# A change to a kernel

A Trainium2 kernel in raw Bass. Each change is traced through the code before it is run; then its result is given, and at the end why.

## The inputs

From the reference program:

~~~python
kernel_name = 'mk_gnn_resnorm_d4_gnn_r32_0a8a3d'
~~~

The reference program's inputs, by name, type and shape:

~~~text
x: float32 [3125, 256]
src: int32 [50000]
dst: int32 [50000]
edge_attr_10: float32 [50000, 10]
edge_attr_4: float32 [50000, 4]
L0_gnn_w_in: float32 [256, 256]
L0_gnn_b_in: float32 [256]
L0_gnn_ln1_g: float32 [2, 256]
L0_gnn_ln1_b: float32 [2, 256]
L0_gnn_ln2_g: float32 [2, 256]
L0_gnn_ln2_b: float32 [2, 256]
L0_gnn_wq: float32 [2, 256, 256]
L0_gnn_bq: float32 [2, 256]
L0_gnn_wk: float32 [2, 256, 256]
L0_gnn_bk: float32 [2, 256]
L0_gnn_wv: float32 [2, 256, 256]
L0_gnn_bv: float32 [2, 256]
L0_gnn_wo: float32 [2, 256, 256]
L0_gnn_bo: float32 [2, 256]
L0_gnn_w1: float32 [2, 256, 1024]
L0_gnn_b1: float32 [2, 1024]
L0_gnn_w2: float32 [2, 1024, 256]
L0_gnn_b2: float32 [2, 256]
L1_gnn_W: float32 [256, 64]
L1_gnn_Wl: float32 [4, 64]
L1_gnn_Wr: float32 [4, 64]
L1_gnn_b: float32 [64]
L2_gnn_W1: float32 [256, 256]
L2_gnn_b1: float32 [256]
L2_gnn_W2: float32 [256, 256]
L2_gnn_b2: float32 [256]
L2_gnn_a: float32 [1]
L3_gnn_w_00_0: float32 [64, 64]
L3_gnn_w_11_0: float32 [64, 64]
L3_gnn_w_01_1: float32 [64, 64]
L3_gnn_w_10_1: float32 [64, 64]
L3_gnn_fc_w1: float32 [10, 64]
L3_gnn_fc_w2: float32 [64, 1]
~~~

## The kernel

This version passes the check below. Parts that the changes do not touch are left out, as marked.

~~~python
import numpy as np
import concourse.bass as bass
# ... lines 3 to 8 stand in the diff
NN = 3125
NE = 50000
W = 25
NP = W * 128
C = 391
T = 416
G = T // 4
SB = 26
L = SB * 128
# ... lines 18 to 20 left out
class Queue:
    def __init__(self, nc, eng, name):
        self.eng = eng
        self.sem = nc.alloc_semaphore("done_" + name)
        self.n = 0
        self.seen = {}
    def wait(self, *marks):
        for m in marks:
            if m is None:
                continue
            sem, v = m
            k = id(sem)
            if self.seen.get(k, 0) < v:
                self.eng.wait_ge(sem, v)
                self.seen[k] = v
    def mark(self, ins):
        ins.then_inc(self.sem, 1)
        self.n += 1
        return (self.sem, self.n)
class Slot:
    def __init__(self, nc, name):
        self.sem = nc.alloc_semaphore(name)
        self.n = 0
    def mark(self, ins):
        ins.then_inc(self.sem, 16)
        self.n += 16
        return (self.sem, self.n)
def program(nc, a, out, dbg=None, stop=99):
    v = Queue(nc, nc.vector, "dve")
    s = Queue(nc, nc.scalar, "act")
    p = Queue(nc, nc.tensor, "pe")
    g = Queue(nc, nc.gpsimd, "pool")
    y = Queue(nc, nc.sync, "sp")
    V, S, P, GP, SY = nc.vector, nc.scalar, nc.tensor, nc.gpsimd, nc.sync
# ... lines 55 to 65 stand in the diff
        ap = arena[:, o:o + n]
        if len(dims) == 1:
            return ap
        names = "abcd"[:len(dims)]
        return ap.rearrange("p (%s) -> p %s" % (" ".join(names), " ".join(names)),
                            **{names[i]: dims[i] for i in range(len(dims))})
    o_pa = take(T * 8)
    o_pb = take(T * 2)
    o_misc = take(4 * T + 1280)
    o_B = take(L + 8)
    o_S = take(T * 16)
    o_acc = take(W * 272)
# ... lines 78 to 87 stand in the diff
    mo = [o_misc]
    def misc(*dims, dt=F):
        ap = view(mo[0], *dims)
        mo[0] += int(np.prod(dims))
        assert mo[0] <= o_misc + 4 * T + 1280
        return ap if dt == F else ap.bitcast(dt)
    wd_i = misc(T, dt=I)
    ws_i = misc(T, dt=I)
    isrc = misc(T, dt=I)
    idst = misc(T, dt=I)
    ident = misc(128)
    iota = misc(128)
    ones = misc(128)
    tri = misc(128)
    sh_f = misc(128)
    sh_b = misc(128)
    g0 = misc(1)
    g1 = misc(1)
# ... lines 106 to 119 stand in the diff
    g.mark(GP.memset(ones, 1.0))
    g.mark(GP.memset(tri, 1.0))
    g.mark(GP.memset(sh_f, 0.0))
    g.mark(GP.memset(sh_b, 0.0))
    g.mark(GP.memset(g0, 0.0))
    m = g.mark(GP.memset(g1, 0.0))
    g.wait(m)
    def sel(t, base, mult, op, fill, pat=[[-1, 128]]):
        return g.mark(GP.affine_select(out=t, in_=t, compare_op=op, fill=fill, base=base,
                                       pattern=pat, channel_multiplier=mult))
    sel(ident, 0, 1, ALU.not_equal, 1.0)
# ... lines 131 to 135 left out
    m_i = g.mark(GP.iota(iota.bitcast(I), [[1, 128]], base=0, channel_multiplier=0))
    tstart = view(o_S, T)
    g.mark(GP.iota(tstart.bitcast(I), [[128, T]], base=0, channel_multiplier=0))
    m_i = g.mark(GP.iota(pcol.bitcast(I), [[0, 1]], base=0, channel_multiplier=1))
    v.wait(m_i)
# ... lines 141 to 146 stand in the diff
    OHB = view(big, 25, C)
    FS = view(big + 9776, 25, C)
    assert big + 2 * 9776 <= o_w
    kf = view(o_w, C)
# ... lines 151 to 154 left out
    PW = view(o_ring, C, 8)
# ... lines 156 to 167 left out
    if dbg is not None:
        v.wait(v.mark(V.memset(PB, 0.0)))
    m0 = v.mark(V.memset(srci, NP))
    m1 = v.mark(V.memset(dsti, NP))
    m2 = v.mark(V.memset(PW, 0.0))
    y.wait(m2)
    for (dst_t, nm) in ((srci, "src"), (dsti, "dst")):
        ldc.mark(SY.dma_start(dst_t[0:127, :], a[nm][0:127 * C].rearrange("(p c) -> p c", c=C)))
        ml = ldc.mark(SY.dma_start(dst_t[127:128, 0:NE - 127 * C],
# ... lines 177 to 180 left out
    ldc.mark(SY.dma_start(at4[0:127], a["edge_attr_4"][0:127 * C, :].rearrange("(p c) k -> p c k", c=C)))
    fc1 = view(o_B + 2400, 64)
    fc2 = view(o_B + 2470, 1)
    ldc.mark(SY.dma_start(fc1[0:10, :], a["L3_gnn_fc_w1"]))
    ldc.mark(SY.dma_start(fc2[0:64, :], a["L3_gnn_fc_w2"]))
    ldc.mark(SY.dma_start(a_bc, a["L2_gnn_a"].rearrange("(o k) -> o k", o=1).to_broadcast([128, 1])))
    m_ld = ldc.mark(SY.dma_start(at4[127:128, 0:NE - 127 * C, :],
                                 a["edge_attr_4"][127 * C:NE, :].rearrange("(o c) k -> o c k", o=1)))
    emb = [view(o_acc + i * 512, 512) for i in range(4)]
# ... lines 190 to 197 left out
    for i in range(NC4 + 1):
        if i < NC4:
# ... lines 200 to 211 left out
            m_silu[i] = s.mark(S.activation(hid[i % 2][0:64, 0:w4], bank[i % 2][0:64, 0:w4], ACT.Silu,
                                            scale=float(np.float32(1) / np.float32(np.sqrt(10.0)))))
# ... lines 214 to 228 left out
    m_pw = v.mark(V.tensor_tensor(PW[:, :, 2:6], at4, rr.unsqueeze(2).to_broadcast([128, C, 4]), ALU.mult))
    m_pw = v.mark(V.memset(PW[:, :, 7:8], 1.0))
    def buckets(field_int, nb, b0, dense_base, padded):
# ... lines 232 to 240 left out
        mc = v.mark(V.tensor_tensor(cnt[:, 1:nb], lastF[:, 1:nb], lastF[:, 0:nb - 1], ALU.subtract))
        p.wait(mc)
# ... lines 243 to 260 left out
        v.wait(v.mark(V.tensor_tensor(off[:, 1:nb], off[:, 1:nb], lastF[:, 0:nb - 1], ALU.subtract)))
        v.wait(v.mark(V.tensor_scalar(off[:, 0:nb], off[:, 0:nb], -1.0, None, ALU.add)))
        fb = FS[:, 0:nb, :]
        v.wait(v.mark(V.tensor_tensor(fb, fb, off[:, 0:nb].unsqueeze(2).to_broadcast([128, nb, C]), ALU.add)))
        v.wait(v.mark(V.tensor_tensor(fb, fb, OHB[:, 0:nb, :], ALU.mult)))
        v.wait(v.mark(V.tensor_reduce(t1, fb.rearrange("p b c -> p c b"), AX, ALU.add)))
# ... lines 267 to 270 left out
    def scatter(targets, rows, words, src_tile, m_pos, m_src):
        g.wait(m_pos, m_src)
        for c in range(C):
            k = c % KS
            if sct[k].n:
                g.wait((sct[k].sem, sct[k].n))
# ... lines 277 to 279 left out
        return [(sct[k].sem, sct[k].n) for k in range(KS)]
# ... lines 281 to 292 left out
    def reload(targets, ncol, words, dst, marks):
        y.wait(*marks)
        n = ncol * words
        parts = [view(o_acc + k * 3328, n) for k in range(KS)]
        y.wait((v.sem, v.n))
# ... lines 298 to 301 left out
        mm = v.mark(V.tensor_tensor(parts[2], parts[2], parts[3], ALU.add))
        v.wait(mm)
        mm = v.mark(V.tensor_tensor(dst, parts[0], parts[2], ALU.add))
# ... lines 305 to 313 left out
    def padded_rows():
# ... lines 315 to 319 left out
        v.wait(v.mark(V.scalar_tensor_tensor(posf, t1, float(T), posf, ALU.mult, ALU.add)))
        v.wait(v.mark(V.tensor_scalar(kf, kf, float(W), 1e6, ALU.is_ge, ALU.mult)))
        v.wait(v.mark(V.tensor_tensor(posf, posf, kf, ALU.add)))
        return v.mark(V.tensor_copy(posi, posf))
    def windows(wi):
        wide = view(o_acc, T, 24)
        v.wait(v.mark(V.tensor_tensor(wide, tstart.unsqueeze(2).to_broadcast([128, T, 24]),
                                      base[:, 1:25].unsqueeze(1).to_broadcast([128, T, 24]), ALU.is_ge)))
        v.wait(v.mark(V.tensor_reduce(wi, wide, AX, ALU.add)))
# ... lines 329 to 344 left out
    marks = scatter(tg1, R1, 8, PW, mpos, m_pw)
# ... lines 346 to 359 left out
    mm = reload(tg1, C, 8, PW.rearrange("p c k -> p (c k)"), marks)
# ... lines 361 to 372 left out
    v.wait(v.mark(V.tensor_scalar(T4[:, :, 3], T4[:, :, 2], -PADKEY, PADKEY, ALU.mult, ALU.add)))
    v.wait(v.mark(V.tensor_tensor(T4[:, :, 1], T4[:, :, 1], T4[:, :, 3], ALU.add)))
    v.wait(v.mark(V.scalar_tensor_tensor(PB[:, :, 1], wf_s, -128.0, T4[:, :, 1], ALU.mult, ALU.add)))
# ... lines 376 to 378 left out
    v.wait(v.mark(V.tensor_scalar(PA[:, :, 7], PA[:, :, 7], -PADKEY, PADKEY, ALU.mult, ALU.add)))
# ... lines 380 to 385 left out
    bank_rd = [None] * 8
    def to_scan(src, dst, m_src):
        p.wait(m_src)
        last = None
        for q in range(0, SB, 4):
            n = min(4, SB - q)
            bk = (q // 4) % 4
            p.wait(bank_rd[bk])
            for k in range(n):
                mm = P.matmul(bank[bk][:, k * 128:(k + 1) * 128],
                              src[:, (q + k) * 128:(q + k + 1) * 128],
                              ident, start=True, stop=True)
# ... lines 398 to 400 left out
    def from_scan(src, m_src, use):
        p.wait(m_src)
        for j in range(SB):
            bk = j % 4
            p.wait(bank_rd[bk])
            mt = p.mark(P.matmul(bank[bk][:, 0:128], src[:, j * 128:(j + 1) * 128], ident, start=True, stop=True))
# ... lines 407 to 415 left out
    v.wait(v.mark(V.tensor_scalar(B[:, 0:L], B[:, 0:L], NEG, None, ALU.mult)))
# ... lines 417 to 426 left out
    def put_flag(j, ps, mt):
        v.wait(mt)
# ... lines 429 to 438 left out
    p.wait((v.sem, v.n))
# ... lines 440 to 444 left out
    def segment_max(SP, FB, BB, m_in):
        v.wait(m_in)
        for back in (False, True):
            dst = BB if back else FB
            st = B[:, 1:L + 1][:, ::-1] if back else B[:, 0:L]
            sp = SP[:, ::-1] if back else SP
            dv = dst[:, ::-1] if back else dst
            v.wait(v.mark(V.tensor_tensor_scan(dv, st, sp, NEG, ALU.add, ALU.max)))
            end = dst[:, 0:1] if back else dst[:, L - 1:L]
            p.wait((v.sem, v.n))
# ... lines 455 to 469 left out
            p.wait((v.sem, v.n))
# ... lines 471 to 473 left out
            v.wait(v.mark(V.tensor_tensor_scan(dv, st, sp, ccol, ALU.add, ALU.max)))
# ... lines 475 to 478 left out
    def all_done(*qs):
        return [(q.sem, q.n) for q in qs]
    def fence(*qs):
        ms = all_done(v, s, p, g)
        for q in qs:
            q.wait(*[m for m in ms if m[0] is not q.sem or q is not p])
    def load_w(ap, src):
        return wl.mark(SY.dma_start(ap, src))
    MS = view(o_sm + 256 + 520, 2 * W)
    RS = view(o_sm + 256 + 580, W)
    EP = view(o_sm + 256 + 610, 1)
    m_ep = v.mark(V.memset(EP, 1e-5))
    ST = view(o_sm + 960, 6 * W)
    def ln_stats(X):
# ... lines 493 to 499 left out
        ms = s.mark(S.activation(RS, MS.rearrange("p (w k) -> p w k", k=2)[:, :, 1], ACT.Sqrt, bias=EP))
        v.wait(m, ms)
# ... lines 502 to 504 left out
    def normed(dst, src, w):
        return V.tensor_scalar(dst, src, MS[:, 2 * w:2 * w + 1], RS[:, w:w + 1], ALU.subtract, ALU.mult)
    XN = view(o_ring, 2, 256)
    XT = view(o_ring + 512, 2, 512)
    OUTB = view(o_ring + 1536, 2, 768)
    def transposed(n, get, after, gb=None):
        done = [None] * n
        cp = [None] * n
        def first(w):
            ap, m = get(w)
            p.wait(m, bank_rd[w % 2])
            for k in range(2):
                mm = P.matmul(bank[w % 2][:, k * 128:(k + 1) * 128], ap[:, k * 128:(k + 1) * 128], ident,
                              start=True, stop=True)
            mt = p.mark(mm)
            s.wait(mt)
            if w >= 2:
                s.wait(done[w - 2])
            for k in range(2):
                o = XT[:, w % 2, k * 128:(k + 1) * 128]
                i = bank[w % 2][:, k * 128:(k + 1) * 128]
                if gb is None:
                    cp[w] = s.mark(S.activation(o, i, ACT.Copy))
                else:
                    cp[w] = s.mark(S.activation(o, i, ACT.Identity, scale=gb[0][:, k:k + 1], bias=gb[1][:, k:k + 1]))
            bank_rd[w % 2] = cp[w]
            return mt
# ... lines 532 to 538 left out
    def proj(xt, wt, cols, bk):
        for k in range(2):
            mm = P.matmul(bank[bk][:, 0:cols], xt[:, k * 128:(k + 1) * 128], wt[:, k, :], start=(k == 0), stop=(k == 1))
        return mm
    def rows_bc(ap1, n):
        return ap1.rearrange("(o n) -> o n", o=1).to_broadcast([128, n])
    def kview(ap):
        return ap.rearrange("(k p) n -> p k n", p=128)
# ... lines 547 to 596 stand in the diff
        if k not in regs:
            regs[k] = [q.eng.alloc_register(f"w{j}_{len(regs)}") for j in range(4)]
# ... lines 599 to 605 stand in the diff
                v.wait(marks[k])
                if add.last:
                    v.wait(add.last)
                d = ACC[:, bass.ds(ws[k], 1), 0:width]
                add.last = v.mark(V.tensor_tensor(d, d, bank[bks[k]][:, 0:width].unsqueeze(1), ALU.add))
                bank_rd[bks[k]] = add.last
        add.last = None
        return add
# ... lines 614 to 620 stand in the diff
        y.wait(m)
        xs.mark(SY.dma_start(dst[:, 0:24, :], a["x"][0:3072, :].rearrange("(w p) f -> p w f", p=128)))
        return xs.mark(SY.dma_start(dst[0:NN - 3072, 24, :], a["x"][3072:NN, :]))
    if dbg is not None and stop == 0:
        dd = Slot(nc, "dbg")
        y.wait(*all_done(v, s, p))
        for nm, ap in (("PA", view(o_pa, T * 8)), ("PB", view(o_pb, T * 2)), ("B", view(o_B, L + 1)),
                       ("wd", wd_i.bitcast(F)), ("ws", ws_i.bitcast(F)), ("idst", idst.bitcast(F)), ("locd", locd)):
            m = dd.mark(SY.dma_start(dbg[nm], ap))
# ... lines 630 to 632 left out
    fence(y, v, s, p)
# ... lines 634 to 637 left out
    XX = view(o_acc, W, 256)
# ... lines 639 to 643 left out
        mm = p.mark(proj(xt, w_in, 256, 2 + w % 2))
# ... lines 645 to 647 left out
    transposed(W, lambda w: (XX[:, w, :], mx), aft)
# ... lines 649 to 653 left out
    wo = WM[:, 2320:2832].rearrange("p (k n) -> p k n", k=2)
    bo = WM[:, 2832:3088]
    w1 = WM[:, 0:2048].rearrange("p (k n) -> p k n", k=2)
    w2 = WM[:, 3328:5376].rearrange("p (k n) -> p k n", k=8)
# ... lines 658 to 663 stand in the diff
        load_w(wk, kview(a["L0_gnn_wk"][l]))
        load_w(wv, kview(a["L0_gnn_wv"][l]))
        load_w(bq, rows_bc(a["L0_gnn_bq"][l], 256))
        load_w(bk_, rows_bc(a["L0_gnn_bk"][l], 256))
# ... lines 668 to 684 left out
        def get(w):
            if w >= 2:
                v.wait(mts[w - 2])
            m = v.mark(normed(XN[:, w % 2, :], H[:, w, :], w))
            return XN[:, w % 2, :], m
        def aft(w, xt, m):
            o = OUTB[:, w % 2, :]
            p.wait(m)
            for k, (wt, bb) in enumerate(((wq, bq), (wk, bk_), (wv, bv))):
                bk = 2 + (3 * w + k) % 6
                p.wait(bank_rd[bk])
                mm = p.mark(proj(xt, wt, 256, bk))
                v.wait(mm)
                if k == 0:
# ... lines 699 to 708 stand in the diff
            st_out[w % 2] = tbs.mark(SY.dma_start(VT[w * 128:(w + 1) * 128, :], o[:, 512:768]))
            return mm
        if l == 0:
            tbl = [Slot(nc, "tb0"), Slot(nc, "tb1")]
        n_t, n_d = {}, {}
        done = [None] * W
        cp = [None] * W
        for w in range(W + 1):
            if w < W:
                ap, m = get(w)
                p.wait(m, bank_rd[w % 2])
                for k in range(2):
                    mm = P.matmul(bank[w % 2][:, k * 128:(k + 1) * 128], ap[:, k * 128:(k + 1) * 128], ident,
# ... lines 722 to 726 left out
                for k in range(2):
                    cp[w] = s.mark(S.activation(XT[:, w % 2, k * 128:(k + 1) * 128],
                                                bank[w % 2][:, k * 128:(k + 1) * 128], ACT.Identity,
                                                scale=gb[:, 0, k:k + 1], bias=gb[:, 1, k:k + 1]))
                bank_rd[w % 2] = cp[w]
            if w >= 1:
# ... lines 733 to 759 stand in the diff
        SPs, FB, BB = view(o_acc, L), view(o_acc + L, L), view(o_q, L)
        mm = to_scan(view(o_q, L), SPs, mm)
        v.wait(*all_done(p))
        mm = segment_max(SPs, FB, BB, mm)
        def put_m(j, ps, mt):
            v.wait(mt)
            d = SC.rearrange("p (b j) k -> p j b k", j=SB)[:, j]
            pv = ps.rearrange("p (b h) -> p b h", h=8)
            v.mark(V.tensor_tensor(d[:, :, 0:8], d[:, :, 0:8], pv, ALU.subtract))
            return v.mark(V.tensor_tensor(d[:, :, 8:16], d[:, :, 8:16], pv, ALU.subtract))
        from_scan(FB, mm, put_m)
        s.wait(bank_rd[0], bank_rd[1], bank_rd[2], bank_rd[3])
        me = s.mark(S.activation(SC, SC, ACT.Exp))
        v.wait(me)
# ... lines 774 to 805 stand in the diff
        AG = XN
        rz = view(o_sm + 1112, 8)
        lv = {}
        def ldv(w):
            if w >= 4:
                y.wait(cons[w - 4])
            lv[w] = vb_s[w % 4].mark(SY.dma_start(VB[:, w % 4, :], VT[w * 128:(w + 1) * 128, :]))
# ... lines 813 to 817 left out
        done = [None] * W
        cp = [None] * W
        for w in range(W + 1):
            if w < W:
                if w + 3 < W:
# ... lines 823 to 828 left out
                v.mark(V.tensor_tensor(rz, ACC[:, w, 256:264], ACC[:, w, 264:272], ALU.add))
                ma = v.mark(V.tensor_tensor(ag.rearrange(hd, d=32), VB[:, w % 4, :].rearrange(hd, d=32),
                                            ACC[:, w, 264:272].unsqueeze(2).to_broadcast([128, 8, 32]), ALU.mult))
                cons[w] = ma
                v.wait(ma)
                v.mark(V.tensor_tensor(ag, ag, ACC[:, w, 0:256], ALU.add))
                v.wait(v.mark(V.tensor_scalar(rz, rz, 1e-30, None, ALU.max)))
                v.wait(v.mark(V.reciprocal(rz, rz)))
                m = v.mark(V.tensor_tensor(ag.rearrange(hd, d=32), ag.rearrange(hd, d=32),
                                           rz.unsqueeze(2).to_broadcast([128, 8, 32]), ALU.mult))
                v.wait(m)
                p.wait(m, bank_rd[w % 2])
                for k in range(2):
                    mm = P.matmul(bank[w % 2][:, k * 128:(k + 1) * 128], ag[:, k * 128:(k + 1) * 128], ident,
# ... lines 843 to 848 left out
            if w >= 1:
# ... lines 850 to 854 left out
                v.wait((v.sem, v.n))
                bank_rd[2 + u % 2] = v.mark(V.tensor_tensor(H[:, u, :], H[:, u, :], bank[2 + u % 2][:, 0:256], ALU.add))
        v.wait((v.sem, v.n))
# ... lines 858 to 862 left out
        HT = view(o_acc + 2048, 8, 512)
# ... lines 864 to 866 left out
        for gr in range(7):
            ws_ = list(range(gr * 4, min(gr * 4 + 4, W)))
            n = len(ws_) * 128
            for w in ws_:
# ... lines 871 to 873 left out
                bk = w % 2
                p.wait(m, bank_rd[bk])
# ... lines 876 to 880 left out
                for k in range(2):
                    mc = s.mark(S.activation(XT4[:, gr % 2, k, (w % 4) * 128:(w % 4) * 128 + 128],
                                             bank[bk][:, k * 128:(k + 1) * 128], ACT.Identity,
                                             scale=gb[:, 2, k:k + 1], bias=gb[:, 3, k:k + 1]))
                bank_rd[bk] = mc
            p.wait(mc)
            mh = []
            for j in range(8):
                bk = 2 + j % 4
                p.wait(bank_rd[bk])
# ... lines 891 to 894 left out
                mc = s.mark(S.activation(HT[:, j, 0:n], bank[bk][:, 0:n], ACT.Gelu, bias=b1c[:, j:j + 1]))
                bank_rd[bk] = mc
                mh.append(mc)
            for w in ws_:
                bk = 6 + w % 2
                p.wait(bank_rd[bk])
# ... lines 901 to 908 left out
        v.wait((v.sem, v.n))
# ... lines 910 to 921 left out
    def dump(ap, m):
        dd = Slot(nc, "dbgx")
        y.wait(*all_done(v, s, p), m)
        y.wait(dd.mark(SY.dma_start(dbg["H"].rearrange("(w p) f -> p w f", p=128), ap)))
# ... lines 926 to 928 left out
    fence(y, s, p, v)
# ... lines 930 to 939 left out
    EL = view(o_q, W, 4)
    X1 = view(o_q + 128, 4, 72)
    X1c = view(o_q + 512, 4, 128)
    mz = v.mark(V.memset(X1, 0.0))
    st4 = [Slot(nc, f"x1s{k}") for k in range(4)]
    st_m = [None] * 4
    m_h = (v.sem, v.n)
    x1t_rd = {}
    def aft(w, xt, m):
# ... lines 949 to 951 left out
        for k in range(2):
            mm = P.matmul(bkk[0:64, 128:256], W1_[:, k, :], xt[:, k * 128:(k + 1) * 128], start=(k == 0), stop=(k == 1))
        mm = p.mark(mm)
# ... lines 955 to 957 left out
        mc = s.mark(S.activation(X1c[0:64, w % 4, :], bkk[0:64, 128:256], ACT.Copy))
        p.wait(mc, bank_rd[4 + w % 2])
        x1t_rd[w] = p.mark(P.matmul(bank[4 + w % 2][:, 0:8], X1c[0:64, w % 4, :], wlr[0:64, :], start=True, stop=True))
        v.wait(mz, st_m[w % 4], x1t_rd[w])
        bank_rd[2 + w % 2] = v.mark(V.tensor_copy(X1[:, w % 4, 0:64], bkk[:, 0:64]))
        v.mark(V.tensor_copy(X1[:, w % 4, 64:68], bank[4 + w % 2][:, 4:8]))
        bank_rd[4 + w % 2] = v.mark(V.tensor_copy(EL[:, w, :], bank[4 + w % 2][:, 0:4]))
        y.wait(bank_rd[4 + w % 2])
        st_m[w % 4] = st4[w % 4].mark(SY.dma_start(X1T[w * 128:(w + 1) * 128, :], X1[:, w % 4, :]))
        return mm
    transposed(W, lambda w: (H[:, w, :], m_h), aft)
    v.wait(v.mark(V.memset(ACC, 0.0)))
# ... lines 970 to 1021 stand in the diff
    rs4 = view(o_sm + 1112, 4)
    ex_m = {}
    for w in range(W):
        t = TA[:, w % 4, :]
        v.wait(v.mark(V.tensor_scalar(rs4, ACC[:, w, 256:260], 1e-12, None, ALU.max)))
        v.wait(v.mark(V.reciprocal(rs4, rs4)))
        av = ACC[:, w, 0:256].rearrange(hd, d=64)
        v.wait(v.mark(V.tensor_tensor(av, av, rs4.unsqueeze(2).to_broadcast([128, 4, 64]), ALU.mult)))
        v.wait(v.mark(V.tensor_tensor(av, av, b_1.unsqueeze(1).to_broadcast([128, 4, 64]), ALU.add)))
        m = v.mark(V.tensor_scalar(t, ACC[:, w, 0:256], 0.0, None, ALU.min))
        s.wait(m)
        me = s.mark(S.activation(t, t, ACT.Exp))
        v.mark(V.scalar_tensor_tensor(H[:, w, :], ACC[:, w, 0:256], 0.0, H[:, w, :], ALU.max, ALU.add))
        v.wait(me, (v.sem, v.n))
        v.mark(V.scalar_tensor_tensor(H[:, w, :], t, -1.0, H[:, w, :], ALU.add, ALU.add))
    v.wait((v.sem, v.n))
    norm_all(H)
    if dbg is not None and stop == 2:
        dump(H, None)
        return
    fence(y, s, p, v)
    WA = WM[:, 0:512].rearrange("p (k n) -> p k n", k=2)
    WB = WM[:, 512:1024].rearrange("p (k n) -> p k n", k=2)
    b1_, b2_ = WM[:, 1024:1280], WM[:, 1280:1536]
    load_w(WA, kview(a["L2_gnn_W1"]))
    load_w(WB, kview(a["L2_gnn_W2"]))
    load_w(b1_, rows_bc(a["L2_gnn_b1"], 256))
# ... lines 1049 to 1065 stand in the diff
        transposed(W, lambda w: (src[:, w, :], m_h), aft)
    def hop(table, idx, loc, wi):
        v.wait(v.mark(V.memset(ACC, 0.0)))
# ... lines 1069 to 1090 stand in the diff
        v.wait(v.mark(V.tensor_tensor(ACC[:, :, 0:256], ACC[:, :, 0:256],
                                      ACC[:, :, 256:257].to_broadcast([128, W, 256]), ALU.mult)))
    def prelu(dst, src, tmp):
        v.wait(v.mark(V.tensor_scalar(tmp, src, 0.0, a_bc, ALU.min, ALU.mult)))
        v.wait(v.mark(V.scalar_tensor_tensor(dst, src, 0.0, tmp, ALU.max, ALU.add)))
# ... lines 1096 to 1103 stand in the diff
        v.wait(v.mark(V.tensor_tensor(HX, ACC[:, :, 0:256], bb.unsqueeze(1).to_broadcast([128, W, 256]), ALU.add)))
        if r == 1:
            v.wait(v.mark(V.tensor_tensor(HX, HX, H, ALU.add)))
        prelu(HX, HX, view(o_q, W, 256))
    v.wait(v.mark(V.tensor_tensor(H, H, HX, ALU.add)))
    norm_all(H)
    if dbg is not None and stop == 3:
        dump(H, None)
        return
    fence(y, s, p, v)
# ... lines 1114 to 1120 left out
    mw3 = v.mark(V.tensor_scalar(W1c[0:64, 64:128], W1c[0:64, 64:128], float(1.0 / np.sqrt(3.0)), None, ALU.mult))
    p.wait(m_w, mw3)
    XT3 = view(o_ring, 2, 512)
# ... lines 1124 to 1128 left out
    for w in range(W + 1):
        if w < W:
            p.wait((v.sem, v.n) if w == 0 else None, bank_rd[w % 2])
            for k in range(4):
                src = H[:, w, 0:64] if k == 0 else H[:, w, 64:256].rearrange("p (i m) -> p m i", m=3)[:, k - 1]
                mm = P.matmul(bank[w % 2][0:64, k * 128:(k + 1) * 128], src, ident, start=True, stop=True)
            s.wait(p.mark(mm), x_rd.get(w - 2))
            cp[w] = bank_rd[w % 2] = s.mark(S.activation(XT3[0:64, w % 2, :], bank[w % 2][0:64, :], ACT.Copy))
        if w >= 1:
            u = w - 1
            bk = 2 + u % 2
            p.wait(cp[u], bank_rd[bk])
            for k in range(4):
                mm = P.matmul(bank[bk][:, k * 128:(k + 1) * 128], XT3[0:64, u % 2, k * 128:(k + 1) * 128],
# ... lines 1143 to 1145 left out
            bank_rd[bk] = v.mark(V.tensor_copy(YB[:, u % 4, :], bank[bk][:, :]))
            y.wait(bank_rd[bk])
            y_m[u % 4] = yss[u % 4].mark(SY.dma_start(YT[u * 128:(u + 1) * 128, :], YB[:, u % 4, :]))
    v.wait(v.mark(V.memset(ACC, 0.0)))
    fence(p, s, v, g)
    g.wait(*y_m)
    add = accumulate(256, wd_i)
# ... lines 1153 to 1164 stand in the diff
            ma = s.mark(S.activation(MSG[:, j, k, :].rearrange("p (m o) -> p m o", m=4), r[:, :, 0, :], ACT.Copy,
                                     scale=cc[:, 0:1]))
            c3 = cc[:, 1:4].unsqueeze(2).to_broadcast([128, 3, 64])
# ... lines 1168 to 1174 stand in the diff
            p.wait(bank_rd[bks[k]])
            o_ = oh[:, k * 128:(k + 1) * 128]
            P.matmul(bank[bks[k]][:, 0:256], o_, MSG[:, j, k, :], start=True, stop=False, skip_group_check=True)
            P.matmul(bank[bks[k]][:, 64:256], o_, T1[:, j, k, :], start=False, stop=False, skip_group_check=True)
            for m_ in range(3):
                mm = P.matmul(bank[bks[k]][:, 0:64], o_, T2[:, j, k, m_ * 64:(m_ + 1) * 64], start=False, stop=(m_ == 2),
# ... lines 1181 to 1192 stand in the diff
        hv = H[:, w, 64:256].rearrange("p (o m) -> p o m", m=3)
        v.mark(V.tensor_tensor(hv, hv, ACC[:, w, 64:256].rearrange("p (m o) -> p o m", m=3), ALU.add))
    v.wait((v.sem, v.n))
    m = norm_all(H)
    y.wait(m)
    fin = Slot(nc, "fin")
    fin.mark(SY.dma_start(out[0:3072, :].rearrange("(w p) f -> p w f", p=128), H[:, 0:24, :]))
    m = fin.mark(SY.dma_start(out[3072:NN, :], H[0:NN - 3072, 24, :]))
    y.wait(m)
def kernel(**inputs):
# ... lines 1203 to 1214 left out
    out = nc.dram_tensor("out_0", [NN, 256], F, kind="ExternalOutput").ap()
# ... lines 1216 to 1218 left out
~~~

## The check

Each version is built for the chip and then run in the instruction-level simulator with its race detector on. The run must end, and the outputs must be finite and agree with the reference within bounds. A version can fail by a data race, a semaphore race, a deadlock, NaN or inf, wrong values, a read of memory that it has not written, or a refusal by the build. The simulator fills memory that was never written with NaN and refuses most reads of bytes that still belong to an earlier tile. The race detector takes semaphore waits and drains, with what follows from them, as order. Queue order serves between TensorE's matmuls and transposes, except in the row-tile case below; on another engine it does not order a compute instruction's write after an earlier compute instruction's read, whatever the distance. It also counts as data races, when nothing orders them, two engines on one PSUM bank and 32-partition quadrant, reads included; two matmuls from different row tiles of one tiling mode into one bank and quadrant; and two Pool instructions in which different Q7 cores both read or both write the same 16 partitions, the cores being counted from each operand's start partition. A wait on an engine's compute instruction covers its earlier compute instructions. Most reads of SBUF or PSUM bytes last written under another tensor's name are refused, padding included.

## Change 1, to the kernel above

~~~diff
--- before.py
+++ after.py
@@ -3,6 +3,7 @@
 from concourse import mybir
 F = mybir.dt.float32
 I = mybir.dt.int32
+BF = mybir.dt.bfloat16
 ALU = mybir.AluOpType
 ACT = mybir.ActivationFunctionType
 AX = mybir.AxisListType.X
@@ -55,11 +56,11 @@
     def dram(name, shape, dt=F):
         return nc.dram_tensor(name, shape, dt, kind="Internal").ap()
     top = [0]
-    arena = nc.alloc_sbuf_tensor("arena", [128, 52600], F)
+    arena = nc.alloc_sbuf_tensor("arena", [128, 53200], F)
     def take(n):
         o = top[0]
         top[0] += (n + 7) // 8 * 8
-        assert top[0] <= 52600, top[0]
+        assert top[0] <= 53200, top[0]
         return o
     def view(o, *dims):
         n = int(np.prod(dims))
@@ -78,10 +79,10 @@
     o_h = take(W * 256)
     o_q = take(W * 264)
     o_w = take(5640)
-    o_ring = take(16 * 256)
-    o_wv = take(2 * 1024)
+    o_ring = take(16 * 260)
+    o_wv = take(2 * 4 * 272)
     o_oh = take(3 * 512)
-    o_oht = take(2 * 512)
+    o_oht = take(3 * 256)
     o_sm = take(1200)
     PA = view(o_pa, T, 8)
     PB = view(o_pb, T, 2)
@@ -106,14 +107,16 @@
     a_bc = misc(1)
     pcol = misc(1)
     locd = misc(T)
+    ident16 = misc(64, dt=BF)
     B = view(o_B, L + 1)
     SC = view(o_S, T, 16)
     ACC = view(o_acc, W, 272)
     H = view(o_h, W, 256)
     QT = view(o_q, W, 264)
-    WV = view(o_wv, 2, 1024)
+    WV = view(o_wv, 2, 4 * 272)
     OH = view(o_oh, 3, 512)
-    OHT = view(o_oht, 2, 512)
+    OHT = view(o_oht, 3, 256).bitcast(BF)
+    OHB16 = view(o_oh, 3, 512)[:, :, 0:256].bitcast(BF)
     bank = [nc.alloc_psum_tensor(f"bank{i}", [128, 512], F) for i in range(8)]
     pre = Slot(nc, "pre")
     m = g.mark(GP.memset(ident, 0.0))
@@ -141,6 +144,7 @@
     v.mark(V.tensor_copy(iota, iota.bitcast(I)))
     v.mark(V.tensor_copy(tstart, tstart.bitcast(I)))
     m_const = v.mark(V.tensor_copy(pcol, pcol.bitcast(I)))
+    v.mark(V.tensor_copy(ident16, ident))
     m_g = m_i
     o_key = take(0)
     big = o_acc
@@ -547,50 +551,62 @@
     def col(ap1, k):
         return ap1.rearrange("(k p) -> p k", p=128)
     gs = [Slot(nc, f"gs{i}") for i in range(16)]
-    def edge_loop(table, width, idx, loc, wi, ring_o, ngrp, stageB, expand, need_oht):
+    def edge_loop(table, width, idx, loc, ring_o, ngrp, stages, lag, transposed_oh, oh_at=None):
         ring = view(ring_o, ngrp, 4, width)
-        rd_rows = {}
-        rd_oh = {}
-        rd_oht = {}
-        mg, moh, moht = {}, {}, {}
+        noh = 3 if oh_at is None else 6
+        OH = view(o_oh if oh_at is None else oh_at, noh, 512)
+        st = [{"rows": ring[:, i % ngrp], "oh": OH[:, i % noh, :], "oht": OHT[:, i % 3, :]} for i in range(G)]
+        nst = len(stages)
         def gather(i):
+            d = st[i]
             if i >= ngrp:
-                g.wait(*rd_rows[i - ngrp])
-            ms = []
+                g.wait(*st[i - ngrp]["rows_read"])
+            d["g"] = []
             for k in range(4):
                 sl = (i % ngrp) * 4 + k
-                ms.append(gs[sl].mark(GP.indirect_dma_start(
+                d["g"].append(gs[sl].mark(GP.indirect_dma_start(
                     out=ring[:, i % ngrp, k, :], out_offset=None, in_=table,
                     in_offset=bass.IndirectOffsetOnAxis(ap=idx[:, 4 * i + k:4 * i + k + 1], axis=0))))
-            mg[i] = ms
         def onehot(i):
-            if i >= 3:
-                v.wait(*rd_oh[i - 3])
-            moh[i] = v.mark(V.tensor_tensor(
-                OH[:, i % 3, :].rearrange("p (k n) -> p k n", k=4),
+            d = st[i]
+            if i >= noh:
+                v.wait(*st[i - noh]["oh_read"])
+            o = (OHB16 if transposed_oh is True else OH)[:, i % noh, :]
+            d["moh"] = v.mark(V.tensor_tensor(
+                o.rearrange("p (k n) -> p k n", k=4),
                 loc[:, 4 * i:4 * i + 4].unsqueeze(2).to_broadcast([128, 4, 128]),
                 iota.unsqueeze(1).to_broadcast([128, 4, 128]), ALU.is_equal))
-            if need_oht:
-                p.wait(moh[i], bank_rd[i % 2])
-                for k in range(4):
-                    mm = P.matmul(bank[i % 2][:, k * 128:(k + 1) * 128], OH[:, i % 3, k * 128:(k + 1) * 128],
-                                  ident, start=True, stop=True)
-                mt = p.mark(mm)
-                s.wait(mt)
-                if i >= 2:
-                    s.wait(*rd_oht[i - 2])
-                moht[i] = bank_rd[i % 2] = s.mark(S.activation(OHT[:, i % 2, :], bank[i % 2][:, :], ACT.Copy))
-        ahead = ngrp - 1
-        for i in range(min(ahead, G)):
+        def transpose(i):
+            d = st[i]
+            p.wait(d["moh"], bank_rd[i % 2])
+            src, idn = (OHB16, ident16) if transposed_oh is True else (OH, ident)
+            for k in range(4):
+                mm = P.matmul(bank[i % 2][:, k * 128:(k + 1) * 128], src[:, i % noh, k * 128:(k + 1) * 128],
+                              idn, start=True, stop=True)
+            mt = p.mark(mm)
+            d["oh_read"] = [mt]
+            s.wait(mt)
+            if i >= 3:
+                s.wait(*st[i - 3]["oht_read"])
+            d["moht"] = bank_rd[i % 2] = s.mark(S.activation(OHT[:, i % 3, :], bank[i % 2][:, :], ACT.Copy))
+        for i in range(min(ngrp, G)):
             gather(i)
-        onehot(0)
-        for i in range(G):
-            if i + 1 < G:
-                onehot(i + 1)
-            a_, b_, c_ = stageB(i, ring[:, i % ngrp], OH[:, i % 3, :], OHT[:, i % 2, :], mg[i], moh[i], moht.get(i))
-            rd_rows[i], rd_oh[i], rd_oht[i] = a_, b_, c_
-            if i + ahead < G:
-                gather(i + ahead)
+        nx = 3 if transposed_oh else 1
+        for i in range(nx):
+            onehot(i)
+        if transposed_oh:
+            transpose(0)
+        for it in range(G + nst - 1):
+            if transposed_oh and it + 1 < G:
+                transpose(it + 1)
+            for k in range(nst):
+                if 0 <= it - k < G:
+                    stages[k](it - k, st[it - k])
+            if it + nx < G:
+                onehot(it + nx)
+            j = it - lag + ngrp
+            if ngrp <= j < G:
+                gather(j)
     regs = {}
     def win(q, wi, i):
         k = id(q)
@@ -599,7 +615,8 @@
         q.eng.reg_load(regs[k], wi[0:1, 4 * i:4 * i + 4])
         return [q.eng.snap(r, min_val=0, max_val=W - 1) for r in regs[k]]
     def accumulate(width, wi):
-        def add(i, marks, bks):
+        def add(i, d):
+            marks, bks = d["ms"], d["bks"]
             ws = win(v, wi, i)
             res = []
             for k in range(4):
@@ -614,7 +631,7 @@
     KT, VT = dram("KT", [NP, 256]), dram("VT", [NP, 256])
     X1T = dram("X1T", [NP, 72])
     XA = dram("XA", [NP, 256])
-    MT = [dram(f"MT{i}", [NP, 256]) for i in range(4)]
+    MT = [dram(f"MT{i}", [NP, 260]) for i in range(4)]
     YT = dram("YT", [NP, 512])
     def load_x(dst):
         m = v.mark(V.memset(dst[:, 24, :], 0.0))
@@ -658,6 +675,9 @@
     b1c = WM[:, 3088:3096]
     b2 = WM[:, 3096:3352 - 24] if False else WM[:, 5376:5632]
     scale = 1.0 / np.sqrt(32.0)
+    Q3 = view(o_q, W, 2, 132).bitcast(BF)
+    QL = view(o_acc, W, 132).bitcast(BF)
+    QW = view(o_wv, 264)
     for l in range(2):
         fence(y, v, s, p)
         load_w(wq, kview(a["L0_gnn_wq"][l]))
@@ -699,10 +719,15 @@
                     v.wait(st_out[w % 2])
                 bank_rd[bk] = v.mark(V.tensor_tensor(o[:, k * 256:(k + 1) * 256], bank[bk][:, 0:256], bb, ALU.add))
             v.wait(bank_rd[bk])
-            mq = v.mark(V.tensor_scalar(QT[:, w, 0:256], o[:, 0:256], float(scale), None, ALU.mult))
+            mq = v.mark(V.tensor_scalar(QW[:, 0:256], o[:, 0:256], float(scale), None, ALU.mult))
             v.wait(mq)
-            v.wait(v.mark(V.tensor_tensor(o[:, 0:256], QT[:, w, 0:256], o[:, 256:512], ALU.mult)))
-            ml = v.mark(V.tensor_reduce(QT[:, w, 256:264], o[:, 0:256].rearrange("p (h d) -> p h d", d=32), AX, ALU.add))
+            v.wait(v.mark(V.tensor_tensor(o[:, 0:256], QW[:, 0:256], o[:, 256:512], ALU.mult)))
+            ml = v.mark(V.tensor_reduce(QW[:, 256:264], o[:, 0:256].rearrange("p (h d) -> p h d", d=32), AX, ALU.add))
+            v.wait(ml)
+            v.wait(v.mark(V.tensor_copy(Q3[:, w, 0, :], QW)))
+            v.wait(v.mark(V.tensor_tensor(QW, QW, Q3[:, w, 0, :], ALU.subtract)))
+            v.wait(v.mark(V.tensor_copy(Q3[:, w, 1, :], QW)))
+            v.wait(v.mark(V.tensor_tensor(QL[:, w, :], QW, Q3[:, w, 1, :], ALU.subtract)))
             y.wait(ml)
             tbs = tbl[w % 2]
             tbs.mark(SY.dma_start(KT[w * 128:(w + 1) * 128, :], o[:, 256:512]))
@@ -733,27 +758,36 @@
                 done[w - 1] = aft(w - 1, XT[:, (w - 1) % 2, :], cp[w - 1])
         fence(v, s, p, g)
         g.wait(st_out[0], st_out[1])
-        rd_ps = {}
         WV4 = [WV[:, j, :].rearrange("p (k f) -> p k f", k=4) for j in range(2)]
-        def scores(i, rows, oh, oht, mg, moh, moht):
+        def expand(i, d):
             ws = win(p, wd_i, i)
-            ms = []
+            d["ms"] = []
+            d["bks"] = [2 + (4 * i + k) % 6 for k in range(4)]
             for k in range(4):
-                p.wait(moht, bank_rd[4 + k])
-                ms.append(p.mark(P.matmul(bank[4 + k][:, 0:264], oht[:, k * 128:(k + 1) * 128],
-                                          QT[:, bass.ds(ws[k], 1), :], start=True, stop=True)))
+                bk = d["bks"][k]
+                p.wait(d["moht"], bank_rd[bk])
+                lhs = d["oht"][:, k * 128:(k + 1) * 128]
+                P.matmul(bank[bk][:, 0:264], lhs, Q3[:, bass.ds(ws[k], 1), 0, :], start=True, stop=False)
+                P.matmul(bank[bk][:, 0:264], lhs, Q3[:, bass.ds(ws[k], 1), 1, :], start=False, stop=False)
+                d["ms"].append(p.mark(P.matmul(bank[bk][:, 0:264], lhs, QL[:, bass.ds(ws[k], 1), :],
+                                               start=False, stop=True)))
+            d["oht_read"] = [d["ms"][3]]
+        def scores(i, d):
             tmp = WV4[i % 2]
-            mv = []
             for k in range(4):
-                v.wait(ms[k], mg[k])
-                mv.append(v.mark(V.tensor_tensor(tmp[:, k, :], rows[:, k, :], bank[4 + k][:, 0:256], ALU.mult)))
-                s.wait(ms[k], mv[k])
-                bank_rd[4 + k] = s.mark(S.activation(SC[:, 4 * i + k, 8:16], bank[4 + k][:, 256:264], ACT.Copy))
-            v.wait(mv[3])
+                bk = d["bks"][k]
+                v.wait(d["ms"][k], d["g"][k])
+                mv = v.mark(V.tensor_tensor(tmp[:, k, 0:256], d["rows"][:, k, :], bank[bk][:, 0:256], ALU.mult))
+                s.wait(d["ms"][k], mv)
+                bank_rd[bk] = s.mark(S.activation(SC[:, 4 * i + k, 8:16], bank[bk][:, 256:264], ACT.Copy))
+            d["rows_read"] = [mv]
+            v.wait(mv)
             v.mark(V.tensor_reduce(SC[:, 4 * i:4 * i + 4, 0:8],
-                                   tmp.rearrange("p k (h d) -> p k h d", d=32), AX, ALU.add))
-            return [mv[3]], [moht], [ms[3]]
-        edge_loop(KT, 256, isrc, locd, wd_i, o_ring, 4, scores, None, True)
+                                   tmp[:, :, 0:256].rearrange("p k (h d) -> p k h d", d=32), AX, ALU.add))
+        def both(i, d):
+            expand(i, d)
+            scores(i, d)
+        edge_loop(KT, 256, isrc, locd, o_ring, 4, [both], 0, True)
         SP8 = view(o_q, SB, 16, 8)
         fence(v, s, p)
         mm = v.mark(V.tensor_tensor(SP8, blocked(SC[:, :, 0:8]), blocked(SC[:, :, 8:16]), ALU.max))
@@ -774,32 +808,30 @@
         v.mark(V.tensor_tensor(SC[:, :, 8:16], SC[:, :, 8:16], FL.unsqueeze(2).to_broadcast([128, T, 8]), ALU.mult))
         m_acc0 = v.mark(V.memset(ACC, 0.0))
         v.wait(m_acc0)
-        fence(p, v, g)
+        fence(p, v, g, s)
         add = accumulate(272, wd_i)
-        def values(i, rows, oh, oht, mg, moh, moht):
+        def weigh(i, d):
             j = i % 2
             w_ = WV4[j]
-            v.wait(*mg, *( [rdwv[j]] if rdwv[j] else []))
-            mw = v.mark(V.tensor_tensor(w_.rearrange("p k (h d) -> p k h d", d=32),
-                                        rows.rearrange("p k (h d) -> p k h d", d=32),
+            v.wait(*d["g"], rdwv[j])
+            s.wait(rdwv[j])
+            mc = s.mark(S.activation(w_[:, :, 256:272], SC[:, 4 * i:4 * i + 4, :], ACT.Copy))
+            mw = v.mark(V.tensor_tensor(w_[:, :, 0:256].rearrange("p k (h d) -> p k h d", d=32),
+                                        d["rows"].rearrange("p k (h d) -> p k h d", d=32),
                                         SC[:, 4 * i:4 * i + 4, 0:8].unsqueeze(3).to_broadcast([128, 4, 8, 32]), ALU.mult))
-            p.wait(mw, moh)
-            ms = []
-            bks = [4 * (i % 2) + k for k in range(4)]
+            d["rows_read"] = [mw]
+            p.wait(mw, mc, d["moh"])
+            d["ms"] = []
+            d["bks"] = [4 * (i % 2) + k for k in range(4)]
             for k in range(4):
-                p.wait(bank_rd[bks[k]])
-                P.matmul(bank[bks[k]][:, 0:256], oh[:, k * 128:(k + 1) * 128], w_[:, k, :], start=True, stop=True)
-                ms.append(p.mark(P.matmul(bank[bks[k]][:, 256:272], oh[:, k * 128:(k + 1) * 128], SC[:, 4 * i + k, :],
-                                          start=True, stop=True)))
-            rdwv[j] = ms[3]
-            pend.append((i, ms, bks))
-            if len(pend) > 1:
-                add(*pend.pop(0))
-            return [mw], [ms[3]], []
+                bk = d["bks"][k]
+                p.wait(bank_rd[bk])
+                d["ms"].append(p.mark(P.matmul(bank[bk][:, 0:272], d["oh"][:, k * 128:(k + 1) * 128], w_[:, k, :],
+                                               start=True, stop=True)))
+            rdwv[j] = d["ms"][3]
+            d["oh_read"] = [rdwv[j]]
         rdwv = [None, None]
-        pend = []
-        edge_loop(VT, 256, isrc, locd, wd_i, o_ring, 4, values, None, False)
-        add(*pend.pop(0))
+        edge_loop(VT, 256, isrc, locd, o_ring, 4, [weigh, add], 0, False)
         fence(v, s, p, y)
         VB = view(o_q, 4, 256)
         vb_s = [Slot(nc, f"vb{l}{k}") for k in range(4)]
@@ -970,52 +1002,73 @@
     fence(p, s, v, g)
     g.wait(*st_m)
     locs = PB[:, :, 1]
-    E4 = view(o_q + 1100, 2, 16)
-    Z4 = view(o_q + 1140, 2, 16)
+    E4 = view(o_q + 1100, 3, 16)
+    Z4 = view(o_q + 1160, 3, 16)
+    EL3 = view(o_q + 1220, W, 6).bitcast(BF).rearrange("p w (c h) -> p w c h", c=3)
+    v.wait((v.sem, v.n))
+    v.wait(v.mark(V.tensor_copy(EL3[:, :, 0, :], EL)))
+    v.wait(v.mark(V.tensor_tensor(EL, EL, EL3[:, :, 0, :], ALU.subtract)))
+    v.wait(v.mark(V.tensor_copy(EL3[:, :, 1, :], EL)))
+    v.wait(v.mark(V.tensor_tensor(EL3[:, :, 2, :], EL, EL3[:, :, 1, :], ALU.subtract)))
+    p.wait((v.sem, v.n))
     add = accumulate(260, ws_i)
-    rdwv, rdz = [None, None], [None, None]
-    pend = []
-    def gat(i, rows, oh, oht, mg, moh, moht):
+    rdwv = [None, None]
+    rde = [None, None, None]
+    def logits(i, d):
         j = i % 2
         ws = win(p, ws_i, i)
-        p.wait(moht, bank_rd[2 + j])
+        p.wait(d["moht"], bank_rd[2 + j])
         for k in range(4):
-            mm = P.matmul(bank[2 + j][:, 4 * k:4 * k + 4], oht[:, k * 128:(k + 1) * 128], EL[:, bass.ds(ws[k], 1), :],
-                          start=True, stop=True)
+            mm = P.matmul(bank[2 + j][:, 12 * k:12 * k + 12], d["oht"][:, k * 128:(k + 1) * 128],
+                          EL3[:, bass.ds(ws[k], 1), :, :], start=True, stop=True)
         mel = p.mark(mm)
-        v.wait(mel, *mg, rdwv[j])
-        z, e = Z4[:, j, :], E4[:, j, :]
+        d["oht_read"] = [mel]
+        j3 = i % 3
+        v.wait(mel, *d["g"], rde[j3])
+        z, e = Z4[:, j3, :], E4[:, j3, :]
         z3 = z.rearrange("p (k h) -> p k h", h=4)
-        m = v.mark(V.tensor_tensor(z3, bank[2 + j][:, 0:16].rearrange("p (k h) -> p k h", h=4), rows[:, :, 64:68], ALU.add))
-        bank_rd[2 + j] = m
+        bank_rd[2 + j] = m = v.mark(V.tensor_reduce(
+            z3, bank[2 + j][:, 0:48].rearrange("p (k c h) -> p k h c", k=4, c=3), AX, ALU.add))
+        v.wait(m)
+        m = v.mark(V.tensor_tensor(z3, z3, d["rows"][:, :, 64:68], ALU.add))
         v.wait(m)
         m = v.mark(V.scalar_tensor_tensor(z, z, 0.2, z, ALU.mult, ALU.max))
-        s.wait(m, rdwv[j])
-        me = s.mark(S.activation(e, z, ACT.Exp))
-        v.wait(me)
-        w_ = WV[:, j, :].rearrange("p (k h d) -> p k h d", k=4, h=4)
-        mw = v.mark(V.tensor_tensor(w_[:, 0:4],
-                                    rows[:, :, 0:64].unsqueeze(2).to_broadcast([128, 4, 4, 64]),
-                                    e.rearrange("p (k h) -> p k h", h=4).unsqueeze(3).to_broadcast([128, 4, 4, 64]),
-                                    ALU.mult)) if False else None
+        s.wait(m, rde[j3])
+        d["me"] = s.mark(S.activation(e, z, ACT.Exp))
+    def weigh1(i, d):
+        j = i % 2
+        e = E4[:, i % 3, :]
+        w_ = WV[:, j, :].rearrange("p (k f) -> p k f", k=4)
+        v.wait(d["me"], rdwv[j])
+        s.wait(rdwv[j], d["me"])
+        mc = s.mark(S.activation(w_[:, :, 256:260], e.rearrange("p (k h) -> p k h", h=4), ACT.Copy))
         for k in range(4):
-            mw = v.mark(V.tensor_tensor(w_[:, k], rows[:, k, 0:64].unsqueeze(1).to_broadcast([128, 4, 64]),
+            mw = v.mark(V.tensor_tensor(w_[:, k, 0:256].rearrange("p (h d) -> p h d", h=4),
+                                        d["rows"][:, k, 0:64].unsqueeze(1).to_broadcast([128, 4, 64]),
                                         e[:, 4 * k:4 * k + 4].unsqueeze(2).to_broadcast([128, 4, 64]), ALU.mult))
-        p.wait(mw, moh)
-        ms = []
-        bks = [4, 5, 6, 7]
-        if pend:
-            add(*pend.pop(0))
+        d["rows_read"] = [mw]
+        rde[i % 3] = mw
+        d["mw"] = [mw, mc]
+    def gather1(i, d):
+        p.wait(*d["mw"], d["moh"])
+        d["ms"] = []
+        d["bks"] = [4, 5, 6, 7]
+        j = i % 2
+        w_ = WV[:, j, :].rearrange("p (k f) -> p k f", k=4)
         for k in range(4):
             p.wait(bank_rd[4 + k])
-            P.matmul(bank[4 + k][:, 0:256], oh[:, k * 128:(k + 1) * 128], WV[:, j, k * 256:(k + 1) * 256], start=True, stop=True)
-            ms.append(p.mark(P.matmul(bank[4 + k][:, 256:260], oh[:, k * 128:(k + 1) * 128], e[:, 4 * k:4 * k + 4],
-                                      start=True, stop=True)))
-        rdwv[j] = ms[3]
-        pend.append((i, ms, bks))
-        return [mw], [ms[3]], [mel]
-    edge_loop(X1T, 72, idst, locs, ws_i, o_ring, 4, gat, None, True)
-    add(*pend.pop(0))
+            d["ms"].append(p.mark(P.matmul(bank[4 + k][:, 0:260], d["oh"][:, k * 128:(k + 1) * 128], w_[:, k, 0:260],
+                                           start=True, stop=True)))
+        rdwv[j] = d["ms"][3]
+        d["oh_read"] = [rdwv[j]]
+    d1 = {}
+    def add_gather(i, d):
+        if i:
+            add(i - 1, d1[i - 1])
+        d1[i] = d
+        gather1(i, d)
+    edge_loop(X1T, 72, idst, locs, o_ring, 4, [logits, weigh1, add_gather], 1, "both", oh_at=o_q + 2048)
+    add(G - 1, d1[G - 1])
     fence(v, s)
     hd = "p (h d) -> p h d"
     TA = view(o_ring, 4, 256)
@@ -1049,17 +1102,19 @@
     m_w = load_w(b2_, rows_bc(a["L2_gnn_b2"], 256))
     p.wait(m_w)
     v.wait(m_w)
-    ST8 = view(o_q, 8, 256)
+    ST8 = view(o_q, 8, 260)
     sts = [Slot(nc, f"st{k}") for k in range(8)]
     st_m = [None] * 8
     HX = view(o_S, W, 256)
     def to_table(dst, src, wt):
+        v.wait(*st_m)
+        mst = v.mark(V.memset(ST8, 1.0))
         m_h = (v.sem, v.n)
         def aft(w, xt, m):
             p.wait(m, bank_rd[2 + w % 2])
             mm = p.mark(proj(xt, wt, 256, 2 + w % 2))
-            v.wait(mm, st_m[w % 8])
-            bank_rd[2 + w % 2] = v.mark(V.tensor_copy(ST8[:, w % 8, :], bank[2 + w % 2][:, 0:256]))
+            v.wait(mm, mst, st_m[w % 8])
+            bank_rd[2 + w % 2] = v.mark(V.tensor_copy(ST8[:, w % 8, 0:256], bank[2 + w % 2][:, 0:256]))
             y.wait(bank_rd[2 + w % 2])
             st_m[w % 8] = sts[w % 8].mark(SY.dma_start(dst[w * 128:(w + 1) * 128, :], ST8[:, w % 8, :]))
             return mm
@@ -1069,22 +1124,17 @@
         fence(p, s, v, g)
         g.wait(*st_m)
         add = accumulate(257, wi)
-        pend = []
-        def body(i, rows, oh, oht, mg, moh, moht):
-            ms = []
-            bks = [4 * (i % 2) + k for k in range(4)]
-            p.wait(moh)
+        def body(i, d):
+            d["ms"] = []
+            d["bks"] = [4 * (i % 2) + k for k in range(4)]
+            p.wait(d["moh"])
             for k in range(4):
-                p.wait(bank_rd[bks[k]], mg[k])
-                P.matmul(bank[bks[k]][:, 0:256], oh[:, k * 128:(k + 1) * 128], rows[:, k, :], start=True, stop=True)
-                ms.append(p.mark(P.matmul(bank[bks[k]][:, 256:257], oh[:, k * 128:(k + 1) * 128], ones[:, 0:1],
-                                          start=True, stop=True)))
-            pend.append((i, ms, bks))
-            if len(pend) > 1:
-                add(*pend.pop(0))
-            return [ms[3]], [ms[3]], []
-        edge_loop(table, 256, idx, loc, wi, o_ring, 4, body, None, False)
-        add(*pend.pop(0))
+                bk = d["bks"][k]
+                p.wait(bank_rd[bk], d["g"][k])
+                d["ms"].append(p.mark(P.matmul(bank[bk][:, 0:257], d["oh"][:, k * 128:(k + 1) * 128],
+                                               d["rows"][:, k, 0:257], start=True, stop=True)))
+            d["rows_read"] = d["oh_read"] = [d["ms"][3]]
+        edge_loop(table, 260, idx, loc, o_ring, 4, [body, add], 0, False)
         v.wait((v.sem, v.n))
         v.wait(v.mark(V.tensor_scalar(ACC[:, :, 256:257], ACC[:, :, 256:257], 1.0, None, ALU.max)))
         v.wait(v.mark(V.reciprocal(ACC[:, :, 256:257], ACC[:, :, 256:257])))
@@ -1096,8 +1146,9 @@
     for r in range(2):
         to_table(MT[2 * r], H if r == 0 else HX, WA if r == 0 else WB)
         hop(MT[2 * r], isrc, locd, wd_i)
-        y.wait((v.sem, v.n))
-        st_m[0] = sts[0].mark(SY.dma_start(MT[2 * r + 1].rearrange("(w p) f -> p w f", p=128), ACC[:, :, 0:256]))
+        m = v.mark(V.memset(ACC[:, :, 256:260], 1.0))
+        y.wait(m)
+        st_m[0] = sts[0].mark(SY.dma_start(MT[2 * r + 1].rearrange("(w p) f -> p w f", p=128), ACC[:, :, 0:260]))
         v.wait(st_m[0])
         hop(MT[2 * r + 1], idst, locs, ws_i)
         bb = b1_ if r == 0 else b2_
@@ -1153,12 +1204,12 @@
     MSG = view(o_S, 2, 4, 256)
     T1 = view(o_S + 2048, 2, 4, 192)
     T2 = view(o_S + 3584, 2, 4, 192)
-    pend = []
     rdm = [None, None]
-    def tp(i, rows, oh, oht, mg, moh, moht):
+    def tp(i, d):
         j = i % 2
-        v.wait(*mg, rdm[j])
-        s.wait(*mg, rdm[j])
+        rows, oh = d["rows"], d["oh"]
+        v.wait(*d["g"], rdm[j])
+        s.wait(*d["g"], rdm[j])
         for k in range(4):
             r = rows[:, k, :].rearrange("p (m t o) -> p m t o", m=4, t=2)
             cc = PA[:, 4 * i + k, 2:6]
@@ -1168,7 +1219,7 @@
             v.mark(V.tensor_tensor(T1[:, j, k, :].rearrange("p (m o) -> p m o", m=3),
                                    r[:, 0:1, 1, :].to_broadcast([128, 3, 64]), c3, ALU.mult))
             mv = v.mark(V.tensor_tensor(T2[:, j, k, :].rearrange("p (m o) -> p m o", m=3), r[:, 1:4, 1, :], c3, ALU.mult))
-        p.wait(ma, mv, moh)
+        p.wait(ma, mv, d["moh"])
         ms = []
         bks = [4 * (i % 2) + k for k in range(4)]
         for k in range(4):
@@ -1181,12 +1232,9 @@
                               skip_group_check=True)
             ms.append(p.mark(mm))
         rdm[j] = ms[3]
-        pend.append((i, ms, bks))
-        if len(pend) > 1:
-            add(*pend.pop(0))
-        return [ma, mv], [ms[3]], []
-    edge_loop(YT, 512, isrc, locd, wd_i, o_q, 3, tp, None, False)
-    add(*pend.pop(0))
+        d["ms"], d["bks"] = ms, bks
+        d["rows_read"], d["oh_read"] = [ma, mv], [ms[3]]
+    edge_loop(YT, 512, isrc, locd, o_q, 3, [tp, add], 0, False)
     v.wait((v.sem, v.n))
     for w in range(W):
         v.mark(V.tensor_tensor(H[:, w, 0:64], H[:, w, 0:64], ACC[:, w, 0:64], ALU.add))
~~~

### Trace

1. Hunks in order.
- BF dtype name.
- Arena 52600 to 53200 words; `o_ring`, `o_wv`, `o_oht` resized.
- `ident16`; `WV` 2x1088; `OHT` three bf16 slots; `OHB16`, a bf16 view of `o_oh`.
- Copy of `ident` into `ident16`.
- `edge_loop` rewritten: per-group dicts `st[i]`, stages, separate `transpose`.
- `add(i, d)`; `MT` rows become 260 wide.
- `Q3`, `QL`, `QW`: three-part bf16 split of Q at `o_q`, `o_acc`, `o_wv`.
- Attention `expand`/`scores`, then `weigh` with one 272-column matmul.
- L1: `EL3`, `logits`, `weigh1`, `add_gather`, one-hots at `o_q + 2048`, six slots.
- L2: 260-wide tables with a ones column.
- L3: `tp` moved to the dict interface.

2. Space. Sum of takes: 3328 + 832 + 2944 + 3336 + 6656 + 6800 + 6400 + 6600 + 5640 + 4160 + 2176 + 1536 + 768 + 1200 = 52376 words, under the assertion of 53200. The arena is 53200 * 4 = 212800 bytes per partition. The Trainium skill's SBUF page gives 224 KiB active less 16 KiB of descriptor scratch, about 208 KiB, so it just fits. `misc`: 1664 + 768 + 4 + 416 = 2852, plus 64 for `ident16` = 2916, under 2944.

3. `ident16`. Is `ident` finished when the vector copy reads it? `v.wait(m_i)` stands above on the last Pool mark and covers the earlier selects. Its PE readers come after `p.wait(d["moh"])`, a later vector mark. Ordered.

4. Q split. `QW` is a single buffer; does window w+1's `mq` overwrite it while the last subtract into `QL` of window w still reads it? The printed `v.wait(bank_rd[bk])` just before `mq` waits on a vector mark later than that subtract. Each remainder is exact in fp32, and the three bf16 parts carry about 24 bits. `QL` takes 25 * 132 = 3300 words of `o_acc`; the next printed writer there is `to_scan`, after `fence(v, s, p)`.

5. First loop, `edge_loop(KT, ..., [both], 0, True)`. Before the loop: gathers 0 to 3, one-hots 0 to 2, `transpose(0)`. At it=0: `transpose(1)`, `both(0)`, `onehot(3)` waits `st[0]["oh_read"]`, which `transpose(0)` set; `gather(4)` waits `st[0]["rows_read"]`, set by `scores(0)`. At it=2, `transpose(3)` reads `st[0]["oht_read"]`. In `expand` the line is `d["oht_read"] = [d["ms"][3]]`, so the key exists from it=0. Middle trip it=50: `transpose(51)` reads `st[48]["oht_read"]`, set at it=48. Last, it=103: no further transpose, one-hot or gather.

6. Banks in that loop. Transposes use 0 and 1; `expand` uses 2 + (4i+k)%6: group 0 takes 2,3,4,5 and group 1 takes 6,7,2,3. ACT waits `mv` before reading the bank, and its mark becomes `bank_rd[bk]`, so PE waits for both readers. The three matmuls form one start/stop group. `tmp` of group i is overwritten at i+2; the vector wait on `mv` in group i+1 covers the reduction of group i.

7. Values loop. `fence(p, v, g, s)` now includes ACT, which reads `SC` for columns 256:272. PE waits `mw, mc`, and both writers wait `rdwv[j]`. At it=2, `onehot(3)` reads `st[0]["oh_read"]`, set by `weigh(0)`. There is no transpose, so `oht_read` is never needed. The added trip it=104 runs `add(103)`.

8. L1 layout. `E4` ends at 1148, `Z4` spans 1160 to 1208, `EL3` 1220 to 1370, the one-hots 2048 to 5120, inside the 6600 words of `o_q`; `EL` (0 to 100), `X1` and `X1c` (to 1024) do not overlap. The split is followed by `p.wait((v.sem, v.n))`.

9. L1 loop keys. `edge_loop(..., [logits, weigh1, add_gather], 1, "both", oh_at=o_q + 2048)`: the string is truthy, so `nx` = 3 and `transpose` runs. It writes OHT slot i%3 and, under `if i >= 3:`, executes `s.wait(*st[i - 3]["oht_read"])`. Which stage here stores `"oht_read"`? The dicts start fresh in each call with only `"rows"`, `"oh"` and `"oht"`. `transpose` stores `"oh_read"` and `"moht"`. `logits` is the stage that reads `d["oht"]`, and after `mel = p.mark(mm)` its line is `d["oh_read"] = [mel]`, under the other key. `weigh1` stores `"rows_read"` and `"mw"`; `gather1` stores `"ms"`, `"bks"`, `"oh_read"`. None stores `"oht_read"`.

10. Trips by hand. Before the loop: `transpose(0)`, i < 3. it=0: `transpose(1)`, `logits(0)`. it=1: `transpose(2)`, `logits(1)`, `weigh1(0)`. it=2: `transpose(3)` looks up `st[0]["oht_read"]`. `logits(0)` has run and left `"oh_read"` only. The Python lookup raises KeyError while the instructions are being emitted. G is 104, so the trip is always reached, and this stage sits on the normal path (the `stop` returns need `dbg`). The program is never completed.

11. Remaining places, briefly. In `to_table`, `v.wait(*st_m)` precedes the memset of `ST8`, and `mst` is waited before the copies, so columns 256:260 are written. Between the two `hop` calls, `ACC[:, :, 256:260]` is set to 1.0 before the 260-wide store. In L3, `tp` sets `rows_read`, `oh_read`, `ms` and `bks`, and its loop never transposes.

12. Weighing. Layouts, banks and the attention loops hold up on the printed lines. The missing `"oht_read"` in the L1 path is certain, independent of any schedule, and strikes at construction time before a simulation could start. The forecast is that building the kernel stops with an exception at `transpose(3)` of the X1T loop, which counts as a failure at the build.

Verdict before the run: the build refuses it (chance of passing: 3 in 100).

### Result

The version passed the check.

## Why change 1 passed

A near version failed with a data race:

~~~text
RaceCondition: Single-core race (core 0)
READ(arena) without proper synchronization with prior op WRITE(arena) which is Activation instruction #734, but this READ is only synchronized with Activation instructions through #733.
Prior Instruction I-24880 : ACT Activation wait:S[done_dve]>=1511 out=[dt.float32@arena_set+10440:[[53200, 128], [1, 6656]]] in=[dt.float32@arena_set+10440:[[53200, 128], [1, 6656]], 0, 1, 0] func=ActivationFunctionType.Exp  update:S[done_act]++1
[cut]
~~~

From that version to this one (the hunks that bear on the fault; 9 others are left out):

~~~diff
--- before.py
+++ after.py
@@ -807,5 +809,5 @@
         m_acc0 = v.mark(V.memset(ACC, 0.0))
         v.wait(m_acc0)
-        fence(p, v, g)
+        fence(p, v, g, s)
         add = accumulate(272, wd_i)
         def weigh(i, d):
@@ -1039,5 +1041,5 @@
         w_ = WV[:, j, :].rearrange("p (k f) -> p k f", k=4)
         v.wait(d["me"], rdwv[j])
-        s.wait(rdwv[j])
+        s.wait(rdwv[j], d["me"])
         mc = s.mark(S.activation(w_[:, :, 256:260], e.rearrange("p (k h) -> p k h", h=4), ACT.Copy))
         for k in range(4):
~~~

The change moves a read of `SC` onto ACT: in `weigh`, `mc = s.mark(S.activation(w_[:, :, 256:272], SC[:, 4 * i:4 * i + 4, :], ACT.Copy))`. Before, PE read those columns as a matmul operand and `fence(p, v, g)` ordered it. On the first two groups `s.wait(rdwv[j])` waits for nothing, because `rdwv` starts as `[None, None]`. The line that orders the Copy is therefore `fence(p, v, g, s)`. `fence` excludes a queue's own semaphore only for `p`, so ACT waits for its own `S.activation(SC, SC, ACT.Exp)` and for the vector multiply by `FL`.

The near version had `fence(p, v, g)`. Its message names an Exp writing 6656 words at arena offset 10440. The printed takes put `o_S` at 3328 + 832 + 2944 + 3336 = 10440, so that write is the whole-`SC` Exp. A later read was synchronised with ACT only through #733, not #734. The message does not name the reader, but the added `s` gives new waits to ACT alone, and this Copy is the only printed ACT read of `SC` between that fence and the next one.

The rule comes from the check and the message: only waits and drains order accesses on ACT. In L1, `s.wait(rdwv[j], d["me"])` closes the same kind of gap between `d["me"]` and the Copy of `e`.

On a chip. No chip run of this version is shown, and a pass in the simulator leaves that open.

The trace in hindsight. The forecast was wrong. Step 9 quotes the line after `mel = p.mark(mm)` as `d["oh_read"] = [mel]`, but the diff prints `d["oht_read"] = [mel]`. The claim that no stage stores the key rested on that misquotation, so the KeyError in step 10 and the ranking in step 12 fall with it. At it=2, `transpose(3)` finds the key that `logits(0)` stored at it=0. The L1 `"oh_read"` comes from `transpose` and then `gather1`.

Step 7 noticed that the fence now includes ACT, yet never asked what ACT had written to `SC` or what the first `s.wait(rdwv[j])` waits for. The Exp line and `rdwv = [None, None]` were both printed. No step examined `s.wait(rdwv[j], d["me"])` in `weigh1`. The passing version has no second fault from the trace. The sums in steps 2 and 8 recount correctly.

To carry over. When a read moves to another engine's queue, find the last writers of those bytes, that engine's own included, and the wait covering them on the first trip; before reporting a missing dictionary key, re-read the storing line letter by letter.
